# A change to a kernel

A Trainium2 kernel in raw Bass. Each change is traced through the code before it is run; then its result is given, and at the end why.

## The inputs

From the reference program:

~~~python
kernel_name = 'mk_perceiver_d4_seqx_r4_7c42d2'
~~~

The reference program's inputs, by name, type and shape:

~~~text
x: float32 [16, 64, 256]
ctx_512: float32 [16, 1601, 128]
L0_xattn_ln1_g: float32 [256]
L0_xattn_ln1_b: float32 [256]
L0_xattn_ln2_g: float32 [256]
L0_xattn_ln2_b: float32 [256]
L0_xattn_a1_wq: float32 [16, 256, 32]
L0_xattn_a1_wk: float32 [16, 256, 32]
L0_xattn_a1_wv: float32 [16, 256, 32]
L0_xattn_a1_li1_w: float32 [512, 256]
L0_xattn_a1_li1_b: float32 [256]
L0_xattn_a1_lnx_g: float32 [256]
L0_xattn_a1_lnx_b: float32 [256]
L0_xattn_a1_lny_g: float32 [256]
L0_xattn_a1_lny_b: float32 [256]
L0_xattn_a1_ln3_g: float32 [256]
L0_xattn_a1_ln3_b: float32 [256]
L0_xattn_a1_li2_w: float32 [256, 1024]
L0_xattn_a1_li2_b: float32 [1024]
L0_xattn_a1_li3_w: float32 [1024, 256]
L0_xattn_a1_li3_b: float32 [256]
L0_xattn_a2_wq: float32 [16, 256, 32]
L0_xattn_a2_wk: float32 [16, 128, 32]
L0_xattn_a2_wv: float32 [16, 128, 32]
L0_xattn_a2_li1_w: float32 [512, 256]
L0_xattn_a2_li1_b: float32 [256]
L0_xattn_a2_lnx_g: float32 [256]
L0_xattn_a2_lnx_b: float32 [256]
L0_xattn_a2_lny_g: float32 [128]
L0_xattn_a2_lny_b: float32 [128]
L0_xattn_a2_ln3_g: float32 [256]
L0_xattn_a2_ln3_b: float32 [256]
L0_xattn_a2_li2_w: float32 [256, 1024]
L0_xattn_a2_li2_b: float32 [1024]
L0_xattn_a2_li3_w: float32 [1024, 256]
L0_xattn_a2_li3_b: float32 [256]
L0_attn_Wq: float32 [256, 256]
L0_attn_Wk: float32 [256, 256]
L0_attn_Wv: float32 [256, 256]
L0_attn_Wo: float32 [256, 256]
L0_attn_lq1: float32 [16]
L0_attn_lk1: float32 [16]
L0_attn_lq2: float32 [16]
L0_attn_lk2: float32 [16]
L0_attn_ln_g: float32 [32]
L0_attn_ln_b: float32 [32]
L0_ffn_router_W: float32 [256, 8]
L0_ffn_router_b: float32 [8]
L0_ffn_ln_g: float32 [8, 256]
L0_ffn_ln_b: float32 [8, 256]
L0_ffn_W1: float32 [8, 256, 1024]
L0_ffn_b1: float32 [8, 1024]
L0_ffn_W2: float32 [8, 1024, 256]
L0_ffn_b2: float32 [8, 256]
L1_xattn_Wq: float32 [256, 256]
L1_xattn_bq: float32 [256]
L1_xattn_Wk: float32 [128, 256]
L1_xattn_bk: float32 [256]
L1_xattn_Wv: float32 [128, 256]
L1_xattn_bv: float32 [256]
L1_xattn_Wo: float32 [256, 256]
L1_xattn_bo: float32 [256]
L1_attn_norm_w: float32 [256]
L1_attn_norm_b: float32 [256]
L1_attn_W_in: float32 [256, 512]
L1_attn_W_gate: float32 [256, 512]
L1_attn_W_dt: float32 [512, 512]
L1_attn_b_dt: float32 [512]
L1_attn_W_B: float32 [512, 16]
L1_attn_W_C: float32 [512, 16]
L1_attn_A_log: float32 [512, 16]
L1_attn_W_out: float32 [512, 256]
L1_ffn_router_w: float32 [8, 256]
L1_ffn_w1_w: float32 [8, 1024, 256]
L1_ffn_w1_b: float32 [8, 1024]
L1_ffn_w2_w: float32 [8, 256, 1024]
L1_ffn_w2_b: float32 [8, 256]
L1_ffn_wg_w: float32 [8, 1024, 256]
L1_ffn_wg_b: float32 [8, 1024]
L2_xattn_Wq: float32 [256, 256]
L2_xattn_bq: float32 [256]
L2_xattn_Wk: float32 [128, 256]
L2_xattn_bk: float32 [256]
L2_xattn_Wv: float32 [128, 256]
L2_xattn_bv: float32 [256]
L2_attn_key_w: float32 [256, 256]
L2_attn_key_b: float32 [256]
L2_attn_vq_w: float32 [512, 256]
L2_attn_out_w: float32 [256, 256]
L2_attn_out_b: float32 [256]
L2_ffn_W_gate: float32 [256, 8]
L2_ffn_W1: float32 [8, 256, 1024]
L2_ffn_b1: float32 [8, 1024]
L2_ffn_W2: float32 [8, 1024, 256]
L2_ffn_b2: float32 [8, 256]
L3_xattn_Wq: float32 [256, 256]
L3_xattn_Wkv: float32 [512, 128]
L3_xattn_Wo: float32 [256, 256]
L3_attn_ln_gamma: float32 [256]
L3_attn_ln_beta: float32 [256]
L3_attn_w_qkv: float32 [256, 3072]
L3_attn_w_out: float32 [1024, 256]
L3_attn_b_out: float32 [256]
L3_ffn_router_prob: float32 [4, 512, 4]
L3_ffn_norm_w: float32 [256]
L3_ffn_norm_b: float32 [256]
L3_ffn_q_w: float32 [256, 256]
L3_ffn_q_b: float32 [256]
L3_ffn_k_w: float32 [256, 256]
L3_ffn_k_b: float32 [256]
L3_ffn_v_w: float32 [256, 256]
L3_ffn_v_b: float32 [256]
L3_ffn_o_w: float32 [256, 256]
L3_ffn_o_b: float32 [256]
~~~

## The kernel

This version passes the check below. Parts that the changes do not touch are left out, as marked.

~~~python
from contextlib import ExitStack
import concourse.bass as bass
from concourse import mybir
LAYERS = (0, 1, 2, 3, 4, 5, 6, 7, 8, 9, 10, 11)
F32 = mybir.dt.float32
F32R = mybir.dt.float32r
U32 = mybir.dt.uint32
ALU = mybir.AluOpType
ACT = mybir.ActivationFunctionType
AX_X = mybir.AxisListType.X
P = 128
BATCH, SEQ, DIM = 16, 64, 256
TOKENS = BATCH * SEQ
TILES = TOKENS // P
HALVES = TOKENS // 512
DC = DIM // P
KEYS, CDIM = 1601, 128
# ... lines 18 to 20 left out
EPS = 1e-5
BANKS = 8
# ... lines 23 to 25 left out
        self.sem = sem
        self.past = 0
    def at(self, n):
        return n + self.past
# ... lines 30 to 36 left out
        self.PS = hold.enter_context(nc.psum_tensor("PS", [P, BANKS, 512], F32))
        self.X = self.sb(hold, "residual", [P, TILES, DIM])
        self.ident = self.sb(hold, "ident", [P, P])
# ... lines 40 to 51 left out
def weights(core, own, pre="", **shapes):
# ... lines 53 to 65 left out
def start_loads(block, loads):
    if loads:
        @block.sync
# ... lines 69 to 74 stand in the diff
def normalize(core, src, dst, gain=None, shift=None, loads=(), clear=None, turned=None, twice=False, kept=None):
    nc, PS = core.nc, core.PS
    step, var_ready, dev_ready = core.semaphore("norm_step"), core.semaphore("variance_ready"), core.semaphore("deviation_ready")
    plain_ready = core.semaphore("plain_variance_ready")
    cleared, stats_done, inverted = core.semaphore("zero_ready"), core.semaphore("norm_stats"), core.semaphore("deviation_inverted")
    tile_halves = [range(h * TILES // HALVES, (h + 1) * TILES // HALVES) for h in range(HALVES)]
# ... lines 81 to 89 left out
        half, c = f // chunks, f % chunks
        return c, to[:, c, half * 512:(half + 1) * 512], PS[:, f, :]
    with ExitStack() as own:
# ... lines 93 to 99 left out
        with nc.Block() as block:
# ... lines 101 to 103 left out
                def _(pool):
                    nc.gpsimd.memset(clear[:], 0.0).then_inc(cleared.sem, 1)
                    pool.wait_ge(cleared.sem, cleared.at(1))
            @block.vector
            def _(dve):
                for h, tiles in enumerate(tile_halves):
                    for t in tiles:
                        nc.vector.bn_stats(stats[:, t, :], src[:, t, :]).then_inc(stats_done.sem, 1)
                    dve.wait_ge(stats_done.sem, stats_done.at((2 * h + 1) * len(tiles)))
                    for t in tiles:
                        nc.vector.bn_aggr(moments[:, t, :], stats[:, t, :]).then_inc(stats_done.sem, 1)
                    dve.wait_ge(stats_done.sem, stats_done.at((2 * h + 2) * len(tiles)))
                    at = slice(tiles[0], tiles[-1] + 1)
                    if kept is not None:
                        nc.vector.tensor_scalar(both[:, 1, at], moments[:, at, 1], EPS, None, ALU.add).then_inc(plain_ready.sem, 1)
# ... lines 119 to 123 left out
                    ins.then_inc(var_ready.sem, 1)
# ... lines 125 to 138 left out
                if gain is not None:
                    dve.wait_ge(step.sem, step.at(TILES))
                    for t in range(TILES):
                        nc.vector.scalar_tensor_tensor(dst[:, t, :], dst[:, t, :], rstd[:, t:t + 1], shift[:],
# ... lines 143 to 145 left out
                for f in dve_fills:
                    c, out, bank = place(f)
                    dve.wait_ge(ready.sem, ready.at(f + 1))
                    if to_gain is None:
                        nc.vector.tensor_copy(out, bank).then_inc(by_dve.sem, 1)
# ... lines 151 to 161 stand in the diff
                            last = nc.tensor.transpose(PS[:, f, j * P:(j + 1) * P],
                                                       dst[:, half * 4 + j, c * P:(c + 1) * P], core.ident[:])
                        last.then_inc(ready.sem, 1)
            @block.scalar
            def _(act):
                nc.scalar.activation(warm[:], core.ident[0:1, 0:1], ACT.Sqrt)
                for h, tiles in enumerate(tile_halves):
                    at = slice(tiles[0], tiles[-1] + 1)
                    act.wait_ge(var_ready.sem, var_ready.at(h + 1))
# ... lines 171 to 192 left out
    def _(act):
        wait_weights(core, act)
        for f in range(0, fills, 2):
            act.wait_ge(ready.sem, ready.at(f + 1))
            act_op(f).then_inc(by_act.sem, 1)
    @block.vector
    def _(dve):
        wait_weights(core, dve)
        for f in range(1, fills, 2):
            dve.wait_ge(ready.sem, ready.at(f + 1))
            dve_op(f).then_inc(by_dve.sem, 1)
def wait_bank(pe, f, by_act, by_dve):
    if f >= BANKS:
        by = by_act if f % 2 == 0 else by_dve
        pe.wait_ge(by.sem, by.at((f - BANKS) // 2 + 1))
def turn(core, src, chunks, dst, gain=None, shift=None):
    nc, PS = core.nc, core.PS
# ... lines 210 to 212 left out
        c, half = f // HALVES, f % HALVES
        return c, dst[:, c, half * 512:(half + 1) * 512], PS[:, f % BANKS, :]
    def act_op(f):
        c, out, bank = place(f)
# ... lines 217 to 220 left out
        c, out, bank = place(f)
# ... lines 222 to 227 left out
        def _(pe):
            for f in range(fills):
                c, half = f // HALVES, f % HALVES
                wait_bank(pe, f, by_act, by_dve)
                for j in range(4):
                    last = nc.tensor.transpose(PS[:, f % BANKS, j * P:(j + 1) * P],
                                               src[:, half * 4 + j, c * P:(c + 1) * P], core.ident[:])
                last.then_inc(ready.sem, 1)
# ... lines 236 to 239 left out
def add_normal(core, block, room, moments, both):
    nc, X, step = core.nc, core.X, core.semaphore("plain_step")
    to = [P, TILES, DIM]
    @block.gpsimd
    def _(pool):
        nc.gpsimd.tensor_tensor(room[:], X[:], moments[:, :, 0:1].broadcast_to(to), ALU.subtract).then_inc(step.sem, 1)
        pool.wait_ge(step.sem, step.at(1))
        nc.gpsimd.tensor_tensor(room[:], room[:], both[:, 1].unsqueeze(2).broadcast_to(to), ALU.mult).then_inc(step.sem, 1)
        pool.wait_ge(step.sem, step.at(2))
        nc.gpsimd.tensor_tensor(X[:], X[:], room[:], ALU.add).then_inc(step.sem, 1)
        pool.wait_ge(step.sem, step.at(3))
        step.passed(3)
def linear_turned(core, src, w, dst, bias=None, func=ACT.Identity, rows=P, stores=(), plain_of=None):
    nc, PS = core.nc, core.PS
# ... lines 254 to 258 left out
        m, half = f // HALVES, f % HALVES
        return m, dst[0:rows, m, half * 512:(half + 1) * 512], PS[0:rows, f % BANKS, :]
    def act_op(f):
        m, out, bank = place(f)
        return nc.scalar.activation(out, bank, func, bias=0.0 if bias is None else bias[:, m:m + 1])
    def dve_op(f):
        m, out, bank = place(f)
# ... lines 266 to 268 left out
    with nc.Block() as block:
# ... lines 270 to 273 left out
        def _(pe):
            wait_weights(core, pe)
            for f in range(fills):
# ... lines 277 to 279 left out
                elif f >= BANKS:
                    pe.wait_ge(by_act.sem, by_act.at(f - BANKS + 1))
# ... lines 282 to 290 left out
            def _(act):
                wait_weights(core, act)
                for f in range(fills):
                    act.wait_ge(ready.sem, ready.at(f + 1))
                    act_op(f).then_inc(by_act.sem, 1)
# ... lines 296 to 301 left out
def linear_rows(core, src, w, dst, bias=None, base=None):
    nc, PS = core.nc, core.PS
# ... lines 304 to 307 left out
    with nc.Block() as block:
        @block.tensor
        def _(pe):
            wait_weights(core, pe)
            for f, (t, n, k) in enumerate(fills):
                if f >= BANKS:
                    pe.wait_ge(taken.sem, taken.at(f - BANKS + 1))
# ... lines 315 to 322 left out
        def _(dve):
            for f, (t, n, k) in enumerate(fills):
                dve.wait_ge(ready.sem, ready.at(f + 1))
                if base is None:
                    ins = nc.vector.tensor_copy(dst[:, t, n:n + k], PS[:, f % BANKS, 0:k])
                else:
                    ins = nc.vector.tensor_tensor(dst[:, t, n:n + k], PS[:, f % BANKS, 0:k], base[:, t, n:n + k],
                                                  ALU.add)
# ... lines 331 to 339 stand in the diff
            for n, run in enumerate(steps):
                if n:
                    dve.wait_ge(step.sem, step.at(n))
# ... lines 343 to 349 stand in the diff
    pairs = heads // 2
    deep = pairs // groups
# ... lines 352 to 354 left out
    t_bank, o_bank = 4, 6
    sum_bank, sum_col = (2, 0) if d == 64 else (o_bank, 448)
    s_ready, shifted = core.semaphore("scores_ready"), core.semaphore("scores_shifted")
    exps, summed, masked = core.semaphore("exps_ready"), core.semaphore("row_sums_ready"), core.semaphore("exps_masked")
    moved, inverted = core.semaphore("row_sums_moved"), core.semaphore("row_scale_ready")
    turned, t_act = core.semaphore("squares_turned"), core.semaphore("squares_taken_act")
    o_ready, o_taken = core.semaphore("out_ready"), core.semaphore("out_taken")
    topped, signed, scaled = core.semaphore("row_max_ready"), core.semaphore("row_scale_signed"), core.semaphore("out_scaled")
    tokens = lambda i, y: slice(i * P + y * SEQ, i * P + (y + 1) * SEQ)
    with ExitStack() as own:
# ... lines 365 to 372 left out
        S = PS[:, 0:groups, 0:deep * P].rearrange("p g (k y t) -> p g k y t", y=2, t=SEQ)
        def over_keys(x):
            return x.unsqueeze(4).broadcast_to([P, groups, deep, 2, SEQ])
        with nc.Block() as block:
            @block.tensor
            def _(pe):
# ... lines 379 to 415 left out
                def output(i, f):
                    pe.wait_ge(t_act.sem, t_act.at(i * tfills + f + 1))
                    for j0 in range(f * per_fill, (f + 1) * per_fill, 2):
                        for turn in range(2):
                            for x in range(2):
                                for y in range(2):
                                    j = j0 + (y + turn) % 2
                                    rows = slice(y * SEQ, (y + 1) * SEQ)
                                    at = (j // 2 * 2 + x) * dv
                                    h = j if diff else 2 * j + x
                                    last = nc.tensor.matmul(PS[rows, o_bank + j % 2, at:at + dv], ET[rows, i % 2, j, x * SEQ:(x + 1) * SEQ],
                                                            V[rows, i, h * dv:(h + 1) * dv], start=True, stop=True)
# ... lines 428 to 436 stand in the diff
                    for f in range(tfills):
                        output(i, f)
            @block.vector
            def _(dve):
                def softmax(i):
                    dve.wait_ge(s_ready.sem, s_ready.at(i + 1))
                    nc.vector.tensor_reduce(top[:], S, AX_X, ALU.max).then_inc(topped.sem, 1)
                    dve.wait_ge(topped.sem, topped.at(i + 1))
# ... lines 445 to 451 left out
                def take(i):
# ... lines 453 to 463 left out
                    for b in range(2):
                        by_bank = lambda a: a.rearrange("p (q b x) n -> p b q x n", b=2, x=2)[:, b]
                        scale_of = inverse[:, u].rearrange("p (q b x) -> p b q x", b=2, x=2)[:, b]
                        nc.vector.tensor_tensor(by_bank(to), PS[:, o_bank + b, 0:pairs * dv].rearrange("p (q x n) -> p q x n", x=2, n=dv),
                                                scale_of.unsqueeze(3).broadcast_to([P, pairs // 2, 2, dv]), ALU.mult).then_inc(o_taken.sem, 1)
# ... lines 469 to 480 left out
                def _(pool):
                    for i in range(TILES):
                        pool.wait_ge(exps.sem, exps.at(i + 1))
                        if i >= 2:
                            pool.wait_ge(turned.sem, turned.at((i - 1) * tfills))
                        for k in range(deep):
                            nc.gpsimd.tensor_tensor(kept[:, i % 2, :, k], E[:, i % 2, :, k],
                                                    mask[:].unsqueeze(1).unsqueeze(1).broadcast_to([P, groups, 2, SEQ]),
                                                    ALU.mult).then_inc(masked.sem, 1)
            @block.scalar
            def _(act):
                def take_turned(i, f):
# ... lines 493 to 496 left out
                    nc.scalar.copy(ET[:, i % 2, f * per_fill:(f + 1) * per_fill, :].rearrange("p m s -> p (m s)"),
                                   PS[:, t_bank + n % 2, :]).then_inc(t_act.sem, 1)
# ... lines 499 to 514 left out
def start_stores(core, block, pairs):
# ... lines 516 to 518 left out
    if pairs:
        @block.sync
        def _(sp):
            for dst, src in pairs:
                sp.dma_start(dst, src).then_inc(stored.sem, 16)
            sp.wait_ge(stored.sem, whole)
# ... lines 525 to 529 left out
    def __init__(self, core, own, y_bufs, chunks, blocks, spare=()):
# ... lines 531 to 541 left out
def context_attention(core, room, qT, queries, q_fills, q_cols, norm, gain, wv_of, sums, pairs, heads_in, per_group, unroll,
                      scale, d_out):
    nc, PS = core.nc, core.PS
# ... lines 545 to 548 left out
    var_ready, dev_ready = core.semaphore("variance_ready"), core.semaphore("deviation_ready")
    q_staged = core.semaphores("tile_staged", 2)
    s_ready, m_ready, e_done = core.semaphore("scores_ready"), core.semaphore("max_ready"), core.semaphore("exps_ready")
    turned, t_act, t_dve = core.semaphore("squares_turned"), core.semaphore("lead_taken"), core.semaphore("rest_taken")
    y_lead, y_split, y_begun = core.semaphore("context_lead"), core.semaphore("context_split"), core.semaphore("split_begun")
    o_ready, o_taken = core.semaphore("weighted_ready"), core.semaphore("weighted_taken")
    f_ready, f_taken, step = core.semaphore("out_ready"), core.semaphore("out_taken"), core.semaphore("softmax_step")
# ... lines 556 to 571 left out
    S = (PS[:, 0:2, 0:422], PS[:, 2:4, :].rearrange("p b n -> p (b n)")[:, 0:KEYS - 844])
# ... lines 573 to 577 left out
    with ExitStack() as own:
# ... lines 579 to 807 left out
        def pe_step(pe, it, local, first, tail):
# ... lines 809 to 817 left out
            cut = len(blocks) if per_step == 1 else 2 * len(blocks) // 3
# ... lines 819 to 918 left out
            def _(pool):
                for u in range(unroll):
                    split_rows(pool, 0, u)
                with pool.Fori(1, turns) as it:
                    for u in range(unroll):
                        split_rows(pool, it, u)
            @block.tensor
            def _(pe):
                wait_weights(core, pe)
                run(pe, pe_step, pe_bring)
            @block.scalar
            def _(act):
                wait_weights(core, act)
                nc.scalar.activation(warm[:], core.ident[0:1, 0:1], ACT.Exp)
                run(act, act_step, act_bring)
# ... lines 934 to 979 left out
def turn_sums(core, sums, pairs, d, dst, shift, loads=()):
    nc, PS = core.nc, core.PS
# ... lines 982 to 989 left out
        bank = PS[:, f % BANKS, :].rearrange("p (b a s) -> p b a s", b=4, a=2)[:, :, half, :]
        return out, bank, shift[:, k:k + 1]
    with nc.Block() as block:
        start_loads(block, loads)
        @block.tensor
        def _(pe):
            for f in range(fills):
                c, b4 = f // (BATCH // 4), f % (BATCH // 4)
                if f >= BANKS:
                    by = by_act if f % 2 == 0 else by_dve
                    pe.wait_ge(by.sem, by.at(2 * ((f - BANKS) // 2 + 1)))
                for j in range(4):
                    last = nc.tensor.transpose(PS[:, f % BANKS, j * P:(j + 1) * P],
                                               flat[:, b4 * 4 + j, c * P:(c + 1) * P], core.ident[:])
                last.then_inc(ready.sem, 1)
        @block.scalar
        def _(act):
            wait_weights(core, act)
            for f in range(0, fills, 2):
                act.wait_ge(ready.sem, ready.at(f + 1))
                for half in range(2):
                    out, bank, bias = place(f, half)
                    nc.scalar.activation(out, bank, ACT.Identity, bias=bias).then_inc(by_act.sem, 1)
        @block.vector
        def _(dve):
            wait_weights(core, dve)
            for f in range(1, fills, 2):
                dve.wait_ge(ready.sem, ready.at(f + 1))
                for half in range(2):
                    out, bank, bias = place(f, half)
                    nc.vector.tensor_scalar(out, bank, bias, None, ALU.add).then_inc(by_dve.sem, 1)
    for s in (ready, by_act, by_dve):
        s.passed(fills)
def mlp(core, pre, rows, extra=[]):
# ... lines 1024 to 1030 left out
        normalize(core, rows, hat, loads=w.loads + extra, turned=(hatT, w["ln3_g"], w["ln3_b"]))
        linear_turned(core, hatT, w["li2_w"], inner, w["li2_b"], ACT.Gelu)
        linear_rows(core, inner, w["li3_w"], rows, w["li3_b"], rows)
def l0_xattn(core):
    X, nc = core.X, core.nc
    with ExitStack() as layer:
# ... lines 1037 to 1040 left out
        for a, heads, d in (("a1", 16, 32), ("a2", 16, 32)):
            inner = heads * d
            pre = f"L0_xattn_{a}_"
            with ExitStack() as own:
# ... lines 1045 to 1053 left out
                if a == "a1":
                    R = core.sb(own, "r", [P, TILES, DIM])
                    with ExitStack() as work:
# ... lines 1057 to 1061 left out
                        O = core.sb(work, "o", [P, TILES, inner])
# ... lines 1063 to 1073 left out
                else:
                    with ExitStack() as work:
# ... lines 1076 to 1091 left out
                        R = core.sb(work, "r", [P, TILES, DIM])
                        with ExitStack() as back:
# ... lines 1094 to 1096 left out
                            linear_rows(core, oT, li1["li1_w"], R, li1["li1_b"], U)
                        landed = core.semaphore("weights_landed")
                        residual = (X[:], core.dram["x"].rearrange("(t p) d -> p t d", p=P), landed)
# ... lines 1100 to 1106 stand in the diff
    chunks = bias.shape[1]
    with nc.Block() as block:
        @block.tensor
        def _(pe):
            wait_weights(core, pe)
            for k in range(chunks):
                last = nc.tensor.matmul(PS[:, k, 0:1], wv[:, 0, k * P:(k + 1) * P], shift[:, 0:1], start=True, stop=True)
            last.then_inc(ready.sem, 1)
        @block.vector
        def _(dve):
            wait_weights(core, dve)
            nc.vector.tensor_scalar(scaled[:], wv[:, 0, :], gain[:, 0:1], None, ALU.mult).then_inc(step.sem, 1)
            dve.wait_ge(ready.sem, ready.at(1))
            nc.vector.tensor_copy(bias[:], PS[:, 0:chunks, 0]).then_inc(step.sem, 1)
    ready.passed(1)
    step.passed(2)
def l0_attn(core):
    nc, X = core.nc, core.X
    heads, d, dv, pad = 8, 16, 32, 32
    with ExitStack() as own:
# ... lines 1127 to 1134 left out
        O = core.sb(own, "o", [P, TILES, DIM])
        lam = core.sb(own, "lam", [P, 4])
        normalize(core, X, U, loads=w.loads, turned=(uT, None, None))
# ... lines 1138 to 1152 left out
        O4 = O[:].rearrange("p t (h d) -> p (t h) d", d=dv)
        U4 = U[:].rearrange("p t (h d) -> p (t h) d", d=dv)
        mean = core.sb(own, "mean", [P, rows])
        var = core.sb(own, "variance", [P, rows])
        over = lambda a: a[:].unsqueeze(2).broadcast_to([P, rows, dv])
        along = lambda a: a[:].unsqueeze(1).broadcast_to([P, rows, dv])
        vector_steps(core, [
            lambda: v.tensor_reduce(mean[:], O4, AX_X, ALU.add),
            lambda: v.tensor_scalar(mean[:], mean[:], 1.0 / dv, None, ALU.mult),
# ... lines 1162 to 1179 stand in the diff
            run().then_inc(step.sem, 1)
    step.passed(1)
def top_two(core, own, scores, iota):
    nc, step = core.nc, core.semaphore("vector_step")
    best = core.sb(own, "best", [P, TILES, 8])
    place = core.sb(own, "place", [P, TILES, 8], U32)
    placef = core.sb(own, "place_f", [P, TILES, 8])
# ... lines 1187 to 1192 stand in the diff
                nc.vector.max(best[:, t, :], scores[:, t, :]).then_inc(step.sem, 1)
            dve.wait_ge(step.sem, step.at(TILES))
# ... lines 1195 to 1208 left out
def gate_bias(core, gates, b2, acc, bank, xT=None):
    nc, PS = core.nc, core.PS
# ... lines 1211 to 1218 left out
            def _(pe):
                wait_weights(core, pe)
                for t in range(TILES):
                    last = nc.tensor.transpose(PS[0:EXPERTS, t // 4, (t % 4) * P:(t % 4 + 1) * P], gates[:, t, :], core.ident[:])
                last.then_inc(ready.sem, 1)
                pe.wait_ge(taken.sem, taken.at(1))
                for t in range(TILES):
                    last = nc.tensor.matmul(PS[:, 2 + t // 2, (t % 2) * DIM:(t % 2 + 1) * DIM], gT[:, t, :], b2[:], start=True, stop=True)
                last.then_inc(rows_ready.sem, 1)
            @block.gpsimd
            def _(pool):
                for n, k in enumerate(bank.up_names):
                    pool.wait_ge(up_lead.sem, up_lead.at(n + 1))
                    bank.rest(nc.gpsimd, k)
# ... lines 1233 to 1262 left out
    def __init__(self, core, own, w1, w2, b1, wm=None, bm=None, gain=None, shift=None):
        self.core, self.source = core, {"up": w1, "down": w2}
# ... lines 1265 to 1284 left out
        self.gain, self.shift = vectors("gain", gain, 1), vectors("shift", shift, 1)
# ... lines 1286 to 1290 left out
def experts(core, bank, xT, gates, acc, func):
    nc, PS = core.nc, core.PS
    FC = 4 * DC
    mult, affine = bank.bm is not None, bank.gain is not None
# ... lines 1295 to 1301 left out
    down_ready, down_taken = core.semaphore("down_ready"), core.semaphore("down_taken")
# ... lines 1303 to 1316 left out
            def _(sp):
                with sp.Fori(1, EXPERTS) as e:
                    for k in bank.source:
                        sp.wait_ge(split[k].sem, split[k].at(e))
                        bank.load(sp, k, e)
# ... lines 1322 to 1465 left out
SLOTS = 2 * TOKENS // P + EXPERTS - 1
class RoutedExperts:
    def __init__(self, core, own, pre, up, down, b1, second=None, b_second=None, gain=None, shift=None):
# ... lines 1469 to 1479 left out
def routed_experts(core, bank, rows, first, second, share, b2, iota, func, skip=None):
    nc, PS, X = core.nc, core.PS, core.X
    FC = 4 * DC
    GROUPS = FC // 4
# ... lines 1484 to 1490 stand in the diff
    gT_ready, gT_taken, bias_ready, bias_taken = (core.semaphore("gates_turned"), core.semaphore("gates_moved"),
                                                  core.semaphore("rows_ready"), core.semaphore("rows_taken"))
# ... lines 1493 to 1502 left out
    y_ready, y_moved, summed = core.semaphore("down_ready"), core.semaphore("down_taken"), core.semaphore("gathered_added")
    made = h_ready if mult else up_act
    with ExitStack() as own:
        ones = core.sb(own, "ones", [P, P])
        below = core.sb(own, "below", [P, P])
        both = core.sb(own, "both", [P, TILES, EXPERTS])
# ... lines 1509 to 1528 left out
        spare = core.sb(own, "spare_rows", [P, SLOTS])
# ... lines 1530 to 1546 left out
        with nc.Block() as block:
# ... lines 1548 to 1573 left out
            def _(pool):
# ... lines 1575 to 1589 left out
                for i in range(SLOTS):
# ... lines 1591 to 1593 left out
                    pool.wait_ge(y_moved.sem, y_moved.at(i + 1))
# ... lines 1595 to 1597 left out
            def _(dve):
# ... lines 1599 to 1606 left out
                v.tensor_tensor(below[:], below[:], core.ident[:], ALU.subtract).then_inc(ones_made.sem, 1)
# ... lines 1608 to 1647 left out
                for n in range(2):
                    some = slice(n * TILES, (n + 1) * TILES)
                    v.tensor_tensor(lanes_part[:, some], lane[:].unsqueeze(1).broadcast_to([P, TILES, P]),
                                    lane_of[:, some].unsqueeze(2).broadcast_to([P, TILES, P]), ALU.is_equal).then_inc(lanes_ready.sem, 1)
# ... lines 1652 to 1673 left out
                for i in range(SLOTS + 1):
# ... lines 1675 to 1681 left out
                    if i:
# ... lines 1683 to 1685 left out
                        v.tensor_scalar(ysb[:, (i - 1) % 3, :], PS[:, y_bank + (i - 1) % 2, 0:DIM], slot_gate[:, i - 1:i], None,
                                        ALU.mult).then_inc(y_moved.sem, 1)
                dve.wait_ge(bias_ready.sem, bias_ready.at(1))
                for n, b in enumerate(bias_banks):
                    tiles = X[:, 2 * n:2 * n + 2, :]
                    v.tensor_tensor(tiles, PS[:, b, :].rearrange("p (t d) -> p t d", d=DIM), tiles, ALU.add).then_inc(bias_taken.sem, 1)
                dve.wait_ge(bias_taken.sem, bias_taken.at(4))
                for n in range(TILES // 2):
                    tiles = X[:, 2 * n:2 * n + 2, :]
                    dve.wait_ge(gathered[n].sem, gathered[n].at(16))
                    for k in range(2):
                        if k:
                            dve.wait_ge(summed.sem, summed.at(2 * n + 1))
                        v.tensor_tensor(tiles, yk[:, 2 * n:2 * n + 2, k, :], tiles, ALU.add).then_inc(summed.sem, 1)
# ... lines 1700 to 1731 left out
            def _(pe):
                pe.wait_ge(ones_made.sem, ones_made.at(1))
                pe.wait_ge(counted.sem, counted.at(1))
# ... lines 1735 to 1740 stand in the diff
                        pe.wait_ge(lanes_ready.sem, lanes_ready.at(n // TILES + 1))
# ... lines 1742 to 1747 stand in the diff
                    for t in range(TILES):
                        last = nc.tensor.transpose(PS[0:EXPERTS, t // 4, (t % 4) * P:(t % 4 + 1) * P], gates[:, t, :], core.ident[:])
                    last.then_inc(gT_ready.sem, 1)
                    pe.wait_ge(gT_taken.sem, gT_taken.at(1))
# ... lines 1752 to 1757 stand in the diff
                        pe.wait_ge(x_taken.sem, x_taken.at(DC * i))
                    for c in range(DC):
                        last = nc.tensor.transpose(PS[:, x_bank, c * P:(c + 1) * P], xg[:, i % ahead, c * P:(c + 1) * P], core.ident[:])
# ... lines 1761 to 1776 left out
                def down(i):
# ... lines 1778 to 1780 left out
                    if i >= 2:
                        pe.wait_ge(y_moved.sem, y_moved.at(i - 1))
# ... lines 1783 to 1823 left out
    nc, X = core.nc, core.X
# ... lines 1825 to 1828 left out
        bank = RoutedExperts(core, own, "L0_ffn_", "W1", "W2", "b1", gain="ln_g", shift="ln_b")
# ... lines 1830 to 1847 left out
def l1_ffn(core):
    X = core.X
    with ExitStack() as own:
        w = weights(core, own, L1_ffn_router_w=[P, DC, EXPERTS], L1_ffn_w2_b=[EXPERTS, DIM], iota8=[P, EXPERTS])
        bank = RoutedExperts(core, own, "L1_ffn_", "wg_w", "w2_w", "wg_b", "w1_w", "w1_b")
# ... lines 1853 to 1875 left out
    nc, X = core.nc, core.X
# ... lines 1877 to 1880 left out
        bank = Experts(core, own, d["L2_ffn_W1"], d["L2_ffn_W2"], d["L2_ffn_b1"])
# ... lines 1882 to 1888 left out
        normalize(core, X, U, loads=w.loads + bank.loads, turned=(uT, None, None))
# ... lines 1890 to 1902 left out
    nc, X = core.nc, core.X
# ... lines 1904 to 1944 left out
def masked_queries(core, src, w, Q, made, biased):
    nc, PS = core.nc, core.PS
# ... lines 1947 to 1949 left out
    ident, mask = core.ident, made.head_mask
    def place(f, a):
        c, half = f // HALVES, f % HALVES
# ... lines 1953 to 1973 left out
        def _(act):
            act.wait_ge(constants_made.sem, constants_made.at(2 * DC + 2 if biased else 1))
            for f in range(fills):
                c, out, bank = place(f, 0)
                act.wait_ge(ready.sem, ready.at(f + 1))
                nc.scalar.activation(out, bank, ACT.Identity, bias=made.bq[:, c, 0:1] if biased else 0.0,
                                     scale=mask[:, 0:1]).then_inc(by_act.sem, 1)
# ... lines 1981 to 2033 left out
def head_attention(core, room, Q, made, wv, biased, wo, wo_rows, oT, scale):
    nc, PS = core.nc, core.PS
# ... lines 2036 to 2050 left out
    filled, cleared, inverted = core.semaphore("constants_ready"), core.semaphore("wo_cleared"), core.semaphore("row_scale_ready")
# ... lines 2052 to 2065 left out
        cols = min(512, KEYS - 512 * n)
# ... lines 2067 to 2101 left out
    with ExitStack() as own:
# ... lines 2103 to 2109 left out
        O = core.sb(own, "weighted", [P, 2, 4 * SEQ])
# ... lines 2111 to 2134 left out
            def _(pool):
                nc.gpsimd.memset(wo[:], 0.0).then_inc(cleared.sem, 1)
                nc.gpsimd.memset(M[:], 0.0).then_inc(filled.sem, 1)
                nc.gpsimd.memset(ones[:].bitcast(F32), 1.0).then_inc(filled.sem, 1)
                nc.gpsimd.memset(V[:, :, :, :, d:wide], 1.0).then_inc(filled.sem, 1)
# ... lines 2140 to 2194 left out
                        nc.tensor.matmul(PS[:, bank_of("turned", t, i), 0:many * 2 * P].rearrange("p (k s) -> p k s", k=many), ones[rows, :],
                                         shift[rows, b % 2].rearrange("p c s -> p (c s)").unsqueeze(1).broadcast_to([32, many, 2 * P]),
                                         start=True, stop=False, skip_group_check=True)
# ... lines 2198 to 2203 left out
                                last = nc.tensor.matmul(PS[0:kk, bank_of("turned", t, i), at:at + P],
                                                        kT[rows, b % 2, c, kt * P:kt * P + kk], Q[rows, c, b, :],
                                                        start=False, stop=True, skip_group_check=True)
# ... lines 2207 to 2379 left out
        self.turned = core.sb(own, "context_turned", [CDIM, slots, 2, KEYS])
# ... lines 2381 to 2389 left out
def pair_attention(core, room, qT, wv, bv):
    nc, PS, X = core.nc, core.PS, core.X
# ... lines 2392 to 2396 left out
    S = PS[:, 0:4, :].rearrange("p b n -> p (b n)")
    s_ready, m_ready, e_done = core.semaphore("scores_ready"), core.semaphore("max_ready"), core.semaphore("exps_ready")
    turned, t_act, t_dve = core.semaphore("squares_turned"), core.semaphore("lead_taken"), core.semaphore("rest_taken")
# ... lines 2400 to 2402 left out
    step, sum_done, inv_done, biased = (core.semaphore("softmax_step"), core.semaphore("row_sum_ready"),
                                        core.semaphore("row_scale_ready"), core.semaphore("bias_added"))
    with ExitStack() as own:
        probs = core.sb(own, "probs", [P, 2, KEYS])
        probsT = core.sb(own, "probs_turned", [P, 2, KT, P])
        O = core.sb(own, "weighted", [P, 2, CDIM])
# ... lines 2409 to 2416 left out
            def _(sp):
                for i in range(slots, TILES):
                    sp.wait_ge(o_ready.sem, o_ready.at(i - slots + 1))
                    for dst, src, there in room.loads_of(core, i):
                        sp.dma_start(dst, src).then_inc(there.sem, 16)
            @block.gpsimd
            def _(pool):
                wait_weights(core, pool)
                nc.gpsimd.tensor_tensor(X[:], X[:], bv[:].unsqueeze(1).broadcast_to([P, TILES, DIM]), ALU.add).then_inc(biased.sem, 1)
# ... lines 2426 to 2564 left out
def l2_xattn(core):
    X = core.X
# ... lines 2567 to 2579 left out
def l1_attn(core):
    X = core.X
# ... lines 2582 to 2603 left out
def scan_inputs(core, uT, w_gate, gateT, zT, w_bc, bcT, dtT, e, A):
    nc, PS = core.nc, core.PS
    ready, bc_taken, bc_stored = core.semaphore("fill_ready"), core.semaphore("bc_taken"), core.semaphore("bc_stored")
    soft, step, gate_taken = core.semaphore("softplus_part"), core.semaphore("vector_step"), core.semaphore("gate_taken")
# ... lines 2608 to 2611 left out
    cols = lambda f: slice(f % HALVES * 512, (f % HALVES + 1) * 512)
    steps = [lambda: v.scalar_tensor_tensor(dtT[:], dtT[:], 0.0, e[:], ALU.max, ALU.add),
# ... lines 2614 to 2620 left out
        def _(sp):
            sp.wait_ge(bc_taken.sem, bc_taken.at(bc_fills))
            sp.dma_start(core.dram["bc_turned"], bcT[:, 0, :]).then_inc(bc_stored.sem, 16)
            sp.wait_ge(bc_stored.sem, bc_stored.at(16))
# ... lines 2625 to 2650 left out
        def _(dve):
            for f in range(bc_fills):
                dve.wait_ge(ready.sem, ready.at(f + 1))
                nc.vector.tensor_copy(bcT[:, 0, cols(f)], PS[0:n_bc, f, :]).then_inc(bc_taken.sem, 1)
            dve.wait_ge(soft.sem, soft.at(4))
            for n, run in enumerate(steps):
                if n:
                    dve.wait_ge(step.sem, step.at(n))
                run().then_inc(step.sem, 1)
# ... lines 2660 to 2665 left out
def selective_scan(core, dtz, dt, A, gate, C, states):
    nc, PS = core.nc, core.PS
    ring, pairs, prod_ring, held_ring, rows_ring = 3, 3, 8, 2, 4
    landed = core.semaphores("rows_landed", rows_ring)
    decay_ready, in_ready, h_ready, w_ready, summed = (core.semaphore("decay_ready"), core.semaphore("scan_in_ready"),
# ... lines 2671 to 2678 left out
    cols = lambda h: slice(h * wide, (h + 1) * wide)
    decay_bank = lambda n: PS[:, C + n % 2, :]
    by_pool = lambda n: n % 3 == 1
    before = lambda n, pool: sum(by_pool(k) == pool for k in range(n))
# ... lines 2683 to 2694 left out
            def _(sp):
                for r in range(rows):
                    h, s, u = r // states, r % states, r % rows_ring
                    if r >= rows_ring:
                        last = (r - rows_ring + 1) * C
                        sp.wait_ge(w_ready.sem, w_ready.at(before(last, False)))
                        sp.wait_ge(g_ready.sem, g_ready.at(before(last, True)))
                    sp.dma_start(Bb[:, u, :], bc[s:s + 1, cols(h)].broadcast_to([P, wide])).then_inc(landed[u].sem, 16)
                    sp.dma_start(Cb[:, u, :], bc[s + states:s + states + 1, cols(h)].broadcast_to([P, wide])).then_inc(landed[u].sem, 16)
            @block.scalar
            def _(act):
                nc.scalar.activation(warm[:], core.ident[0:1, 0:1], ACT.Exp)
                for n, (h, s, c) in enumerate(items):
                    if n >= 2:
                        act.wait_ge(h_ready.sem, h_ready.at(n - 1))
                    nc.scalar.activation(decay_bank(n), dt[:, c, cols(h)], ACT.Exp,
                                         scale=A[:, c, s:s + 1]).then_inc(decay_ready.sem, 1)
# ... lines 2712 to 2767 left out
            def _(pe):
                for n, (h, s, c) in enumerate(items):
                    pe.wait_ge(*taken(n))
                    if h and s == 0 and c == 0:
                        pe.wait_ge(y_taken.sem, y_taken.at(h))
                    nc.tensor.matmul(PS[:, c, :], core.ident[:], prod[:, n % prod_ring, :], start=(s == 0),
                                     stop=(s == states - 1)).then_inc(summed.sem, 1)
# ... lines 2775 to 2783 left out
    nc, X = core.nc, core.X
# ... lines 2785 to 2797 left out
        normalize(core, X, U, loads=w.loads, clear=firstT, turned=(uT, None, None))
# ... lines 2799 to 2811 left out
def memory_scan(core, kT, firstT, qT, vT, gather, dst, d):
    nc, PS = core.nc, core.PS
    ring, prod_ring, rows_ring = 3, 6, 4
    landed = core.semaphores("rows_landed", rows_ring)
    k_moved, h_ready, w_ready, summed = (core.semaphore("decay_ready"), core.semaphore("state_ready"),
# ... lines 2817 to 2819 left out
    sums_ready, sums_taken, step = core.semaphore("rows_ready"), core.semaphore("rows_taken"), core.semaphore("vector_step")
# ... lines 2821 to 2827 left out
    with ExitStack() as own:
# ... lines 2829 to 2836 left out
        with nc.Block() as block:
            @block.sync
            def _(sp):
                for e in range(d):
                    u = e % rows_ring
                    if e >= rows_ring:
                        sp.wait_ge(h_ready.sem, h_ready.at((e - rows_ring + 1) * DC))
                    for h in range(per):
                        sp.dma_start(Vb[h * d:(h + 1) * d, :, u, :],
                                     vrows[h, e:e + 1].broadcast_to([d, DC, TOKENS])).then_inc(landed[u].sem, 16)
            @block.scalar
            def _(act):
                for c in range(DC):
                    nc.scalar.copy(keep(c), kT[:, c, :]).then_inc(k_moved.sem, 1)
                for n, to in enumerate((q_sum, cum_sum)):
                    for f in range(fills):
                        act.wait_ge(sums_ready.sem, sums_ready.at(n * fills + f + 1))
                        nc.scalar.copy(to[:, f // HALVES, f % HALVES * 512:(f % HALVES + 1) * 512],
                                       PS[:, f, :]).then_inc(sums_taken.sem, 1)
# ... lines 2856 to 2931 left out
    nc, PS = core.nc, core.PS
    ready, swapped = core.semaphore("fill_ready"), core.semaphore("swapped")
    copied, taken, step = core.semaphore("fill_taken_act"), core.semaphore("fill_taken_dve"), core.semaphore("norm_step")
# ... lines 2935 to 2941 left out
    cols = lambda f: slice(f % HALVES * 512, (f % HALVES + 1) * 512)
# ... lines 2943 to 2966 left out
            def _(act):
                for f in range(fills):
                    act.wait_ge(ready.sem, ready.at(f + 1))
                    nc.scalar.copy(x_of(f), PS[:, f % ring, :]).then_inc(copied.sem, 1)
            @block.gpsimd
            def _(pool):
                wait_weights(core, pool)
                for f in range(fills):
                    pool.wait_ge(swapped.sem, swapped.at(f + 1))
                    x = by_batch(x_of(f))
                    nc.gpsimd.tensor_tensor(x, x, wide(cos), ALU.mult).then_inc(cos_done.sem, 1)
            @block.vector
            def _(dve):
                wait_weights(core, dve)
                for f in range(fills):
                    dve.wait_ge(swapped.sem, swapped.at(f + 1))
                    nc.vector.tensor_tensor(by_batch(part[:, f % 2, :]), by_batch(PS[:, ring + f % ring, :]), wide(sin),
                                            ALU.mult).then_inc(step.sem, 1)
                    dve.wait_ge(step.sem, step.at(f + 1))
                    dve.wait_ge(cos_done.sem, cos_done.at(f + 1))
                    nc.vector.tensor_tensor(x_of(f), x_of(f), part[:, f % 2, :], ALU.add).then_inc(taken.sem, 1)
    for s in (ready, swapped, copied, taken, step, cos_done):
        s.passed(fills)
def l3_attn(core):
# ... lines 2991 to 2993 left out
    X = core.X
# ... lines 2995 to 3013 left out
def l3_ffn(core):
    heads, d = 8, 32
    nc, X = core.nc, core.X
    v = nc.vector
    pre = "L3_ffn_"
    with ExitStack() as own:
# ... lines 3020 to 3029 left out
        O = core.sb(own, "o", [P, TILES, DIM])
        kept = core.sb(own, "moments", [P, TILES, 2]), core.sb(own, "rstd", [P, 2, TILES])
        normalize(core, X, hat, loads=w.loads + masks.loads, turned=(uT, w["norm_w"], w["norm_b"]), twice=True, kept=kept)
# ... lines 3033 to 3045 stand in the diff
                            lambda: v.tensor_tensor(X[:], X[:], O[:], ALU.add)])
def perceiver(nc, dram):
    sublayers = (l0_xattn, l0_attn, l0_ffn, l1_xattn, l1_attn, l1_ffn, l2_xattn, l2_attn, l2_ffn, l3_xattn, l3_attn, l3_ffn)
    dram["ctx_turned"] = nc.dram_tensor("ctx_turned", (BATCH, CDIM, KEYS), F32, kind="Internal").ap()
    with ExitStack() as hold:
        core = Core(nc, dram, hold)
        landed, first = core.semaphore("weights_landed"), core.semaphore("vector_step")
        loads = [(core.X[:], dram["x"].rearrange("(t p) d -> p t d", p=P), landed), (core.ident[:], dram["ident"], landed)]
# ... lines 3054 to 3057 left out
            def _(dve):
                nc.vector.memset(core.ones_row[:], 1.0).then_inc(first.sem, 1)
                wait_weights(core, dve)
            @block.tensor
            def _(pe):
                wait_weights(core, pe)
            @block.scalar
            def _(act):
                wait_weights(core, act)
# ... lines 3067 to 3090 left out
        cols = lambda w: w.transpose(1, 0, 2).reshape(w.shape[1], -1)
# ... lines 3092 to 3211 left out
~~~

## The check

Each version is built for the chip and then run in the instruction-level simulator with its race detector on. The run must end, and the outputs must be finite and agree with the reference within bounds. A version can fail by a data race, a semaphore race, a deadlock, NaN or inf, wrong values, a read of memory that it has not written, or a refusal by the build. The simulator fills memory that was never written with NaN and refuses most reads of bytes that still belong to an earlier tile.

## Change 1, to the kernel above

~~~diff
--- before.py
+++ after.py
@@ -69,6 +69,10 @@
         def _(sp):
             for dst, src, landed in loads:
                 sp.dma_start(dst, src).then_inc(landed.sem, 16)
+def spare_products(core, bank, n, cols=256):
+    for _ in range(n):
+        core.nc.tensor.matmul(core.PS[:, bank, 0:cols], core.ident[:], core.ident[:, 0:SEQ].unsqueeze(1).broadcast_to([P, cols // SEQ, SEQ]),
+                              start=True, stop=True)
 def wait_weights(core, eng):
     landed = core.semaphore("weights_landed")
     eng.wait_ge(landed.sem, landed.past)
@@ -151,11 +155,26 @@
                     else:
                         nc.vector.tensor_scalar(out, bank, to_gain[:, c:c + 1], to_shift[:, c:c + 1],
                                                 ALU.mult, ALU.add).then_inc(by_dve.sem, 1)
-            if turned is not None:
-                @block.tensor
-                def _(pe):
+            spare = BANKS - 1
+            @block.tensor
+            def _(pe):
+                spare_products(core, spare, 1)
+                for h, tiles in enumerate(tile_halves):
+                    for m in range(3):
+                        pe.wait_ge(stats_done.sem, stats_done.at(2 * h * len(tiles) + m + 1))
+                        spare_products(core, spare, 1)
+                pe.wait_ge(var_ready.sem, var_ready.at(len(tile_halves)))
+                spare_products(core, spare, 2)
+                if gain is not None:
+                    for t in range(0, 2 * TILES - 4, 2):
+                        pe.wait_ge(step.sem, step.at(t + 1))
+                        spare_products(core, spare, 1)
+                if turned is not None:
                     for f in range(fills):
                         half, c = f // chunks, f % chunks
+                        if c == 0 and gain is None:
+                            pe.wait_ge(step.sem, step.at(4 * half + 1))
+                            spare_products(core, spare, 2 - half)
                         if c == 0:
                             pe.wait_ge(step.sem, step.at(4 * (half + 1)))
                         for j in range(4):
@@ -331,9 +350,15 @@
                 ins.then_inc(taken.sem, 1)
     ready.passed(len(fills))
     taken.passed(len(fills))
-def vector_steps(core, steps):
+def vector_steps(core, steps, busy=1):
     nc, step = core.nc, core.semaphore("vector_step")
     with nc.Block() as block:
+        @block.tensor
+        def _(pe):
+            for n in range(len(steps)):
+                if n:
+                    pe.wait_ge(step.sem, step.at(n))
+                spare_products(core, BANKS - 1, busy)
         @block.vector
         def _(dve):
             wait_weights(core, dve)
@@ -343,7 +368,7 @@
                 run().then_inc(step.sem, 1)
     step.passed(len(steps))
 def add(core, dst, a, b):
-    vector_steps(core, [lambda: core.nc.vector.tensor_tensor(dst[:], a[:], b[:], ALU.add)])
+    vector_steps(core, [lambda: core.nc.vector.tensor_tensor(dst[:], a[:], b[:], ALU.add)], 3)
 def self_attention(core, qT, kT, V, O, heads, d, dv, scale, mask=None, minus_lam=None):
     nc, PS = core.nc, core.PS
     groups = P // d
@@ -428,9 +453,14 @@
                     if f == tfills - 1:
                         last.then_inc(o_ready.sem, 1)
                 scores(0)
+                spare_products(core, t_bank + 1, 2)
+                pe.wait_ge(topped.sem, topped.at(1))
+                spare_products(core, t_bank + 1, 2)
                 for i in range(TILES):
                     if i + 1 < TILES:
                         scores(i + 1)
+                    if i == 0:
+                        spare_products(core, t_bank + 1, 2 if mask is None else 6)
                     for f in range(tfills):
                         turn_exps(i, f)
                     sums(i)
@@ -1100,7 +1130,7 @@
                         landed.passed(16)
                         mlp(core, pre, R, [residual])
                         vector_steps(core, [lambda: nc.vector.tensor_tensor(R[:], R[:], U[:], ALU.add),
-                                            lambda: nc.vector.tensor_tensor(X[:], X[:], R[:], ALU.add)])
+                                            lambda: nc.vector.tensor_tensor(X[:], X[:], R[:], ALU.add)], 3)
 def value_affine(core, wv, gain, shift, scaled, bias):
     nc, PS = core.nc, core.PS
     ready, step = core.semaphore("rows_ready"), core.semaphore("vector_step")
@@ -1162,18 +1192,21 @@
             lambda: v.tensor_tensor(O4, O4, over(mean), ALU.subtract),
             lambda: v.tensor_tensor(U4, O4, O4, ALU.mult),
             lambda: v.tensor_reduce(var[:], U4, AX_X, ALU.add),
-            lambda: v.tensor_scalar(var[:], var[:], 1.0 / dv, EPS, ALU.mult, ALU.add)])
+            lambda: v.tensor_scalar(var[:], var[:], 1.0 / dv, EPS, ALU.mult, ALU.add)], 3)
         scalar_step(core, lambda: nc.scalar.activation(var[:], var[:], ACT.Sqrt))
         vector_steps(core, [
             lambda: v.reciprocal(var[:], var[:]),
             lambda: v.tensor_tensor(O4, O4, over(var), ALU.mult),
             lambda: v.tensor_tensor(O4, O4, along(w["L0_attn_ln_g"]), ALU.mult),
-            lambda: v.tensor_tensor(O4, O4, along(w["L0_attn_ln_b"]), ALU.add)])
+            lambda: v.tensor_tensor(O4, O4, along(w["L0_attn_ln_b"]), ALU.add)], 3)
         turn(core, O, DC, uT)
         linear_rows(core, uT, w["L0_attn_Wo"], X, None, X)
 def scalar_step(core, run):
     nc, step = core.nc, core.semaphore("scalar_step")
     with nc.Block() as block:
+        @block.tensor
+        def _(pe):
+            spare_products(core, BANKS - 1, 4)
         @block.scalar
         def _(act):
             wait_weights(core, act)
@@ -1187,6 +1220,12 @@
     first = core.sb(own, "first", [P, TILES, EXPERTS])
     second = core.sb(own, "second", [P, TILES, EXPERTS])
     with nc.Block() as block:
+        @block.tensor
+        def _(pe):
+            for n in range(0, 2 * TILES, 4):
+                if n:
+                    pe.wait_ge(step.sem, step.at(n))
+                spare_products(core, BANKS - 1, 1)
         @block.vector
         def _(dve):
             for t in range(TILES):
@@ -1484,7 +1523,7 @@
     ring = bank.ring
     mult, affine = "second" in bank.w, "gain" in bank.col
     up_names = ("up", "second") if mult else ("up",)
-    x_bank, y_bank, small_bank, bias_banks = 4, 5, 7, (2, 3, 4, 7)
+    x_bank, y_bank, spare_bank, small_bank, bias_banks = 4, 5, 6, 7, (2, 3, 4, 7)
     step, ones_made, counted, prefix = (core.semaphore("vector_step"), core.semaphore("ones_made"), core.semaphore("counted"),
                                         core.semaphore("prefix_ready"))
     tile_ready, gates_ready = core.semaphore("tile_expert_ready"), core.semaphore("gates_ready")
@@ -1735,6 +1774,7 @@
                 nc.tensor.matmul(PS[:, small_bank, 0:64], below[:], both[:].rearrange("p t e -> p (t e)"), start=True, stop=True)
                 nc.tensor.matmul(PS[:, small_bank, 64:128], ones[:], both[:].rearrange("p t e -> p (t e)"), start=True,
                                  stop=True).then_inc(prefix.sem, 1)
+                spare_products(core, spare_bank, 10)
                 pe.wait_ge(parts_ready.sem, parts_ready.at(2))
                 for n in range(2 * TILES):
                     if n % TILES == 0:
@@ -1742,6 +1782,7 @@
                     last = nc.tensor.matmul(PS[:, small_bank, 128:128 + 3 * SLOTS], lanes_part[:, n, :],
                                             tiles_part[:, n].rearrange("p v i -> p (v i)"), start=(n == 0), stop=(n == 2 * TILES - 1))
                 last.then_inc(map_ready.sem, 1)
+                spare_products(core, spare_bank, 8)
                 def gate_bias_rows():
                     wait_weights(core, pe)
                     pe.wait_ge(gates_ready.sem, gates_ready.at(1))
@@ -1752,6 +1793,7 @@
                     for t in range(TILES):
                         last = nc.tensor.matmul(PS[:, bias_banks[t // 2], (t % 2) * DIM:(t % 2 + 1) * DIM], gT[:, t, :], b2[:], start=True, stop=True)
                     last.then_inc(bias_ready.sem, 1)
+                    spare_products(core, spare_bank, 16)
                 def turned(i):
                     pe.wait_ge(brought[i % ahead].sem, brought[i % ahead].at(16 * (i // ahead + 1)))
                     if i:
@@ -3033,13 +3075,13 @@
         def cut(c):
             x = uT[:, c, :].rearrange("p (b s) -> p b s", s=SEQ)
             return v.tensor_tensor(x, x, masks["width_turned"][:, c, :].unsqueeze(1).broadcast_to([P, BATCH, SEQ]), ALU.mult)
-        vector_steps(core, [(lambda c: lambda: cut(c))(c) for c in range(DC)])
+        vector_steps(core, [(lambda c: lambda: cut(c))(c) for c in range(DC)], 2)
         linear_turned(core, uT, w["q_w"], qT, w["q_b"])
         linear_turned(core, uT, w["k_w"], kT, w["k_b"], plain_of=(U, *kept))
         linear_rows(core, uT, w["v_w"], V, w["v_b"])
         self_attention(core, qT, kT, V, O, heads, d, d, DIM ** -0.5)
         rows_mask = masks["width_rows"][:].unsqueeze(1).broadcast_to([P, TILES, DIM])
-        vector_steps(core, [lambda: v.tensor_tensor(O[:], O[:], rows_mask, ALU.mult)])
+        vector_steps(core, [lambda: v.tensor_tensor(O[:], O[:], rows_mask, ALU.mult)], 3)
         turn(core, O, DC, uT)
         linear_rows(core, uT, w["o_w"], O, w["o_b"])
         vector_steps(core, [lambda: v.tensor_tensor(O[:], O[:], rows_mask, ALU.mult),
~~~

### Trace

1. Hunks in order.
 - `spare_products`: n fp32 matmuls, `start=True, stop=True`, ident by ident columns, into `PS[:, bank, 0:256]`; no increment.
 - `normalize`: PE block now always present; waits on `stats_done`, `var_ready`, `step`; spares in bank 7.
 - `vector_steps`, `add`, `scalar_step`, `top_two`: a PE block with spares in bank 7, waiting on `step` in two of them.
 - `self_attention`: spares in `t_bank + 1` = 5, and a wait on `topped.at(1)`.
 - `l0_xattn`, `l0_attn`, `l3_ffn`: only the count argument `busy`.
 - `routed_experts`: `spare_bank` = 6; 10 spares after `prefix`, 8 after `map_ready`, 16 after `bias_ready`.

2. Operands of `spare_products`. The stationary operand is [128,128] in SBUF. The moving operand is `ident[:, 0:64]` repeated 256/64 = 4 times, so 256 columns. The output is 256 fp32 = 1 KiB, inside one 2 KiB bank. The output AP is [P,256] where the moving AP is [P,4,64]: could the builder object? The element counts agree, and no printed line shows a check of dimension structure; a small doubt remains. `ident` is loaded by the first block, where PE runs `wait_weights(core, pe)`, so it is written before the first spare.

3. `normalize` counts. TILES = 8, HALVES = 2, so each half has 4 tiles. DVE increments `stats_done` 4 times for `bn_stats` and 4 for `bn_aggr` per half, 16 in all. PE waits for 1, 2, 3 in half 0 and 9, 10, 11 in half 1, all reached. `var_ready` gets one increment per half at `ins.then_inc(var_ready.sem, 1)`, and PE waits for 2. None of these DVE operations waits on PE, so no cycle forms.

4. `step` in `normalize`. With gain, PE waits for 1, 3, ..., 11. DVE waits for `step.at(TILES)` = 8 and then runs 8 `scalar_tensor_tensor`; their increments lie in omitted lines, but the later shift stage would bring the count to 16. Without gain, PE waits for 1 and then 4, and for 5 and then 8; the old wait `step.at(4 * (half + 1))` already needs 4 and 8. Which engine does the first eight is omitted.

5. Bank 7 in `normalize`. The turned fills use `PS[:, f, :]` with two chunks times two halves, f = 0..3. Bank 7 is apart from 0..3. The next use of the bank through PE comes after a spare of this block in PE order: the Trainium skill's PSUM page says matmuls start and complete in program order. So a later `ready` increment covers it.

6. `vector_steps`. With 6 steps PE waits for 1..5, each incremented by `run().then_inc(step.sem, 1)`; with one step there is no wait. DVE never waits for PE. The PE part of `scalar_step` has no wait at all. The step lambdas printed in `l0_attn` and `l3_ffn` touch SBUF tensors, not bank 7.

7. `top_two`. n = 0, 4, 8, 12. The eight `max` instructions reach 8, printed with `step.at(TILES)`. Reaching 12 depends on the following instructions, which are omitted; eight index searches there would supply 16. No contrary line is printed.

8. `self_attention`. Does bank 5 already hold turned squares at the spares? The spares come after `scores(0)`, after `topped.at(1)`, and at i = 0 before `for f in range(tfills): turn_exps(i, f)`. `turn_exps(0, ...)` is the block's first user of bank 5, and the ACT reader `PS[:, t_bank + n % 2, :]` follows it. Scores sit in banks 0..groups-1, at most 3 with 4 groups. `topped` 1 comes from DVE's reduce after `s_ready.at(1)`, which `scores(0)` supplies. Bank 5 is clean here.

9. `routed_experts`, who owns bank 6? The unpacked values are `x_bank` 4, `y_bank` 5, `spare_bank` 6. DVE reads `PS[:, y_bank + (i - 1) % 2, 0:DIM]`, so the down outputs alternate between banks 5 and 6; odd slots lie in 6. The first 10 and 8 spares precede the slot work, since `map_ready` comes first; bank 6 has no y row yet.

10. When does `gate_bias_rows` run? Its products go to banks 2, 3, 4, 7, and DVE reads them only after `for i in range(SLOTS + 1)`, at `dve.wait_ge(bias_ready.sem, ...)`. Bank 4 is also `x_bank`, overwritten by the transposes of every slot. The bias rows survive only if they are written after the transpose of the last slot. The call itself is omitted, but it must lie in the tail of PE's slot work.

11. The tail with numbers. SLOTS = 16 + 8 - 1 = 23 with 8 experts, so the slots are 0..22. Slot 21 is in bank 6, slot 22 in bank 5. `down(22)` waits `y_moved.at(21)`, which means slots 0..20 have been moved. Slot 21's read raises `y_moved` to 22, and no printed PE wait asks for 22. `gate_bias_rows` waits weights, `gates_ready.at(1)` and `gT_taken.at(1)`, then issues the products and 16 spares into bank 6.

12. Could `gT_taken` close it? The DVE loop passes directly from the `y_moved` increment to `bias_ready`, so DVE does not take gT between the loop and that wait. A copy on ScalarE would say nothing of DVE's slot 21 read. A DVE copy in the omitted part of iteration 23 would order it, but nothing printed shows one. The bias banks also leave out 5 and 6, which fits bias products overlapping the last y reads. The spares increment nothing and have no `y_moved` wait of their own.

13. Consequence. A PE write to bank 6 is unordered with DVE's read of slot 21 in bank 6. The PSUM page of the Trainium skill says a TensorE write and a VectorE read on the same bank and quadrant collide, and here even the bytes 0:256 are the same. If the spares land first, the row becomes identity values.

14. Weighing. The waits and banks of the other hunks close, apart from omitted lines. The unordered access to bank 6 is the one fault, and the race detector would meet it in the first routed FFN. It rests on the omitted tail holding no wait for the 22nd `y_moved`. The forecast is a data race.

Verdict before the run: it fails with a data race (chance of passing: 27 in 100).

### Result

The version failed with a data race.

~~~text
PsumBankConflict: PSUM bank conflict (core 0): PE WRITE(PS) and the earlier DVE READ(PS) both use PSUM bank 6, partitions 0-31, and nothing orders them: the earlier instruction is DVE instruction #2389 and engine PE is only synchronized with DVE instructions through #2388.
Prior Instruction I-11705 : DVE TensorScalarPtr wait:S[slot_sums_stored_0]>=112 out=[dt.float32@slot_sums_207_set:[[768, 128], [1, 256]]] in=[dt.float32@PS_set+3072:[[4096, 128], [1, 256]], dt.float32@slot_gates_196_set+21:[[23, 128], [1, 1]]] op0=AluOpType.mult reverse0=False op1=AluOpType.bypass reverse1=False apply_transpose=False is_tensor_scalar_addr=False is_scalar_tensor_tensor=False is_tensor_tensor_scan=False negate_second_output=False  update:S[down_taken]++1
Current Instruction I-12943 :  PE Matmult out=[dt.float32@PS_set+3072:[[4096, 128], [1, 256]]] in=[dt.float32@ident_2_set:[[128, 128], [0, 4], [1, 64]], dt.float32@ident_2_set:[[128, 128], [1, 128]]] start_tensor_calc=True stop_tensor_calc=True tile_size=(128, 128) tile_position=(0, 0) 
~~~

## Trying a fix

Step 13 found this: PS_set+3072 is bank 6, slot_gates offset 21 is slot 21, and DVE #2389 raises y_moved to 22. PE is synchronized only through #2388. The 16 spares after bias_ready need y_moved.at(SLOTS - 1); waiting there leaves the bias products undelayed.

~~~diff
--- before.py
+++ after.py
@@ -1794,4 +1794,5 @@
                         last = nc.tensor.matmul(PS[:, bias_banks[t // 2], (t % 2) * DIM:(t % 2 + 1) * DIM], gT[:, t, :], b2[:], start=True, stop=True)
                     last.then_inc(bias_ready.sem, 1)
+                    pe.wait_ge(y_moved.sem, y_moved.at(SLOTS - 1))
                     spare_products(core, spare_bank, 16)
                 def turned(i):
~~~

The wait orders the spares after the last DVE read of bank 6; slot 22 uses bank 5. The message lists slot 21's read as earlier than the spare, so down(21) precedes it in PE order and the wait can be met. The 23rd increment is ordered behind the counted ones on DVE. The risk is a different tail in L1_ffn, or a conflict in later sublayers, which the first run may not have reached. Chance of passing: 84 in 100.

The patched version passed the check.

The run confirms that `y_moved.at(SLOTS - 1)`, 22, orders the 16 spares behind slot 21's read and that PE can meet it; the patched version was not run on a chip. The patch cures the fault and keeps every spare. It gives up the overlap of those spares with that read, and any PE work that follows them waits as well; the call site of `gate_bias_rows` is left out, so the printed lines do not show what that work is. The value fits because SLOTS is odd: slot 22 lies in bank 5. The other hunks passed together, and none was tested alone.

## Why change 1 failed

The rule comes from the Trainium skill's PSUM page: a TensorE write that meets a VectorE read in one bank and quadrant at the same time is an error with wrong data, so the fault is not only the simulator's. Not run on a chip. Before the change, `gate_bias_rows` wrote only banks outside the y pair, and the ring's own wait `y_moved.at(i - 1)` precedes the down products, whose lines are left out. The 16 spares were its first writes to bank 6, and they came with no wait for the 22nd `y_moved`.

The trace in hindsight. The forecast of a data race was right, and steps 11 to 13 decided it.

Step 13 writes "the bytes 0:256" where it means columns 0:256, which are 1 KiB per partition.

Steps 10 and 12 rested on left-out lines: the call site of `gate_bias_rows` and the wait behind `gT_taken`. The message settles as much as the case needs, since PE lacked the order with slot 21's read. Steps 4, 5 and 7 also leaned on left-out lines; the patched version keeps those hunks and passed in the simulator. That also closes step 2's doubt about the operand shape at the build.

To carry over. When filler matmuls are added to a PSUM bank that another part of the same block uses in rotation, count the semaphore values to see whether PE has waited for the last reader of that bank, since the ring's own wait lags by two slots.
